# Pacing the GpSimd queue's indirect gathers and scatters with waits on their own completion semaphores

A Trainium2 kernel in raw Bass, reviewed for correctness before it was run.

## The reference

~~~python
import numpy as np
import jax
import jax.numpy as jnp
def _softmax(x, axis=-1):
    return jax.nn.softmax(x, axis=axis)
def _gelu(x):
    return jax.nn.gelu(x, approximate=True)
def _silu(x):
    return jax.nn.silu(x)
def _sigmoid(x):
    return jax.nn.sigmoid(x)
def _layernorm(x, axis=-1, eps=1e-05):
    m = jnp.mean(x, axis=axis, keepdims=True)
    v = jnp.var(x, axis=axis, keepdims=True)
    return (x - m) / jnp.sqrt(v + eps)
def _scatter_add(tgt, idx, src, axis=0):
    return tgt.at[idx].add(src)
def _segment_sum(src, seg, n):
    return jax.ops.segment_sum(src, seg, n)
kernel_name = 'mk_gnn_resnorm_d2_gnn_r8_118ed0'
def setup_inputs(seed: int=0):
    np.random.seed(seed)
    _w = jnp.asarray
    def _rec_inputs():
        import jax
        import jax.numpy as jnp
        _gk = jax.random.key(seed)
        x = -0.0002117 + 1 * jax.random.normal(jax.random.fold_in(_gk, 1), (6250, 256), jnp.float32)
        _s = jax.random.randint(jax.random.fold_in(_gk, 2), (50000,), 0, 6250, jnp.int32)
        _d = jax.random.randint(jax.random.fold_in(_gk, 3), (50000,), 0, 6250, jnp.int32)
        _loop = jnp.arange(6250, dtype=jnp.int32)
        src = jnp.concatenate([_s, _d, _loop])
        dst = jnp.concatenate([_d, _s, _loop])
        _o = jnp.argsort(dst, stable=True)
        src = src[_o]
        dst = dst[_o]
        edge_weight = jax.random.uniform(jax.random.fold_in(_gk, 13), (106250,), jnp.float32, 0.0, 0.999998)
        edge_weight_n2 = jax.random.uniform(jax.random.fold_in(_gk, 14), (106250,), jnp.float32, 0.0, 0.999998)
        return (x, src, dst, edge_weight, edge_weight_n2)
    x, src, dst, edge_weight, edge_weight_n2 = _rec_inputs()
    def _L0_gnn_setup():
        import jax, jax.numpy as jnp
        import numpy as np
        N_NODES = 12500
        N_EDGES = 100000
        DIM = 256
        EPS = 1e-05
        key = jax.random.key(seed)
        ks = jax.random.split(key, 12)
        H = DIM
        s = 1.0 / np.sqrt(H)
        s2 = 1.0 / np.sqrt(2 * H)
        return {'feat': jax.random.normal(ks[0], (N_NODES, DIM), dtype=jnp.float32), 'src': jax.random.randint(ks[1], (N_EDGES,), 0, N_NODES, dtype=jnp.int32), 'dst': jax.random.randint(ks[2], (N_EDGES,), 0, N_NODES, dtype=jnp.int32), 'iw': jax.random.uniform(ks[3], (N_EDGES,), dtype=jnp.float32), 'ow': jax.random.uniform(ks[4], (N_EDGES,), dtype=jnp.float32), 'gamma': jnp.ones((DIM,), jnp.float32), 'beta': jnp.zeros((DIM,), jnp.float32), 'W_in': jax.random.uniform(ks[5], (H, H), jnp.float32, -s, s), 'b_in': jax.random.uniform(ks[6], (H,), jnp.float32, -s, s), 'W_out': jax.random.uniform(ks[7], (H, H), jnp.float32, -s, s), 'b_out': jax.random.uniform(ks[8], (H,), jnp.float32, -s, s), 'W_x2i': jax.random.uniform(ks[9], (2 * H, 2 * H), jnp.float32, -s2, s2), 'b_x2i': jax.random.uniform(ks[10], (2 * H,), jnp.float32, -s2, s2), 'W_h2h': jax.random.uniform(ks[11], (H, 2 * H), jnp.float32, -s, s)}
    _L0_gnn_all = _L0_gnn_setup()
    _L0_gnn_in = {k: v for k, v in _L0_gnn_all.items() if k in ('gamma', 'beta', 'W_in', 'b_in', 'W_out', 'b_out', 'W_x2i', 'b_x2i', 'W_h2h')}
    del _L0_gnn_all
    def _L1_gnn_setup():
        import jax, jax.numpy as jnp
        import numpy as np
        N = 12500
        E = 400000
        F_IN = 256
        F_OUT = 256
        def _spmm(edge_index, edge_weight, x, n):
            dst, src = (edge_index[0], edge_index[1])
            msg = edge_weight[:, None] * x[src]
            return jax.ops.segment_sum(msg, dst, num_segments=n)
        key = jax.random.key(seed)
        k1, k2, k3, k4, k5 = jax.random.split(key, 5)
        feature = jax.random.normal(k1, (N, F_IN), dtype=jnp.float32)
        edge_index = jax.random.randint(k2, (2, E), 0, N)
        edge_weight = jax.random.uniform(k3, (E,), dtype=jnp.float32)
        stdv = 1.0 / np.sqrt(F_OUT)
        weight = jax.random.uniform(k4, (F_IN, F_OUT), dtype=jnp.float32, minval=-stdv, maxval=stdv)
        bias = jax.random.uniform(k5, (F_OUT,), dtype=jnp.float32, minval=-stdv, maxval=stdv)
        return {'feature': feature, 'edge_weight': edge_weight, 'weight': weight, 'bias': bias, 'edge_index': edge_index, 'mode': 2}
    _L1_gnn_all = _L1_gnn_setup()
    _L1_gnn_in = {k: v for k, v in _L1_gnn_all.items() if k in ('weight', 'bias')}
    del _L1_gnn_all
    return {'x': x, 'src': src, 'dst': dst, 'edge_weight': edge_weight, 'edge_weight_n2': edge_weight_n2, 'L0_gnn_gamma': _L0_gnn_in['gamma'], 'L0_gnn_beta': _L0_gnn_in['beta'], 'L0_gnn_W_in': _L0_gnn_in['W_in'], 'L0_gnn_b_in': _L0_gnn_in['b_in'], 'L0_gnn_W_out': _L0_gnn_in['W_out'], 'L0_gnn_b_out': _L0_gnn_in['b_out'], 'L0_gnn_W_x2i': _L0_gnn_in['W_x2i'], 'L0_gnn_b_x2i': _L0_gnn_in['b_x2i'], 'L0_gnn_W_h2h': _L0_gnn_in['W_h2h'], 'L1_gnn_weight': _L1_gnn_in['weight'], 'L1_gnn_bias': _L1_gnn_in['bias']}
def reference(x, src, dst, edge_weight, edge_weight_n2, L0_gnn_gamma, L0_gnn_beta, L0_gnn_W_in, L0_gnn_b_in, L0_gnn_W_out, L0_gnn_b_out, L0_gnn_W_x2i, L0_gnn_b_x2i, L0_gnn_W_h2h, L1_gnn_weight, L1_gnn_bias):
    import jax
    import jax.numpy as jnp
    def _L0_gnn_ref(feat, src, dst, iw, ow, gamma, beta, W_in, b_in, W_out, b_out, W_x2i, b_x2i, W_h2h):
        import jax, jax.numpy as jnp
        import numpy as np
        N_NODES = 12500
        N_EDGES = 100000
        DIM = 256
        EPS = 1e-05
        N = feat.shape[0]
        num_steps = 1
        mean = jnp.mean(feat, axis=0)
        var = jnp.var(feat, axis=0)
        h = (feat - mean) * jax.lax.rsqrt(var + EPS) * gamma + beta
        for _ in range(num_steps):
            feat_in = h @ W_in + b_in
            feat_out = h @ W_out + b_out
            a_in = jax.ops.segment_sum(feat_in[src] * iw[:, None], dst, num_segments=N)
            a_out = jax.ops.segment_sum(feat_out[dst] * ow[:, None], src, num_segments=N)
            a = jnp.concatenate((a_in, a_out), axis=1)
            xi = a @ W_x2i + b_x2i
            hh = h @ W_h2h
            i_i, i_n = jnp.split(xi, 2, axis=1)
            h_i, h_n = jnp.split(hh, 2, axis=1)
            input_gate = jax.nn.sigmoid(i_i + h_i)
            new_gate = jnp.tanh(i_n + h_n)
            h = new_gate + input_gate * (h - new_gate)
        return h
    def _L1_gnn_ref(feature, edge_weight, weight, bias, edge_index, mode):
        import jax, jax.numpy as jnp
        import numpy as np
        N = 12500
        E = 400000
        F_IN = 256
        F_OUT = 256
        def _spmm(edge_index, edge_weight, x, n):
            dst, src = (edge_index[0], edge_index[1])
            msg = edge_weight[:, None] * x[src]
            return jax.ops.segment_sum(msg, dst, num_segments=n)
        if mode in (1, 2):
            feature = feature - jnp.mean(feature, axis=0, keepdims=True)
        if mode == 2:
            std = jnp.std(feature, axis=0, ddof=1) + 0.0001
            feature = feature / std
        support = _spmm(edge_index, edge_weight, feature, feature.shape[0])
        output = support @ weight
        return output + bias
    edge_index = jnp.stack([src, dst])
    x = _layernorm(x + _L0_gnn_ref(x, src, dst, edge_weight, edge_weight_n2, L0_gnn_gamma, L0_gnn_beta, L0_gnn_W_in, L0_gnn_b_in, L0_gnn_W_out, L0_gnn_b_out, L0_gnn_W_x2i, L0_gnn_b_x2i, L0_gnn_W_h2h), axis=-1)
    x = _layernorm(x + _L1_gnn_ref(x, edge_weight, L1_gnn_weight, L1_gnn_bias, edge_index, 2), axis=-1)
    return x
_drawn_inputs = setup_inputs
def setup_inputs(seed=0):
    import zlib
    import numpy as np
    out = dict(_drawn_inputs(seed))
    spreads = {'L0_gnn_gamma': (1.0, 0.2), 'L0_gnn_beta': (0.0, 0.1)}
    factors = {'L0_gnn_b_x2i': 8.0}
    for name, (base, spread) in spreads.items():
        noise = np.random.default_rng([zlib.crc32(name.encode()), seed]).standard_normal(out[name].shape)
        drawn = base * np.exp(spread * noise) if base else spread * noise
        out[name] = jnp.asarray(drawn.astype(out[name].dtype))
    for name, factor in factors.items():
        out[name] = (out[name] * factor).astype(out[name].dtype)
    return out
~~~

## The kernel before

This version passed the check below.

Parts that the change does not touch are left out, as marked.

~~~python
import concourse.bass as bass
import concourse.mybir as mybir
from contextlib import ExitStack
P = 128
N, D, E = 6250, 256, 106250
NT = -(-N // P)
NTP = NT + 1
FULL = N // P
TAIL = N - FULL * P
CPG = 4
GE = CPG * P
NG = -(-(E // GE + NT) // 8) * 8
NG_PLAIN = -(-(-(-E // GE)) // 8) * 8
NC = NG * CPG
NM = NG_PLAIN * CPG
NX = NC - NM
UR = 256
NU = E // UR + NT
RW = 4
SUMS = 258
MW = 260
MROWS = NG * GE
SPAN = 6
SPANS = FULL // SPAN
FIRST = 20
GATES = 3
RING = 4
LAST_ROWS = 8
LAST_HOTS = 6
LAST_SUMS = 4
PARTS = E // GE + NT
GATHERED = NG_PLAIN
FREED = GATHERED - LAST_ROWS
UNIT_BITS = 9
FIRST_END = E // GE
EPS = 1e-5
# ... lines 37 to 39 left out
ALU = mybir.AluOpType
ACT = mybir.ActivationFunctionType
AX = mybir.AxisListType
# ... lines 43 to 63 left out
def gnn_program(nc, x, src, dst, edge_weight, edge_weight_n2, gamma, beta, w_in, b_in, w_out, b_out,
                w_x2i, b_x2i, w_h2h, w_l1, b_l1, out):
    ctx = ExitStack()
    with ctx:
        def sb(name, shape, dt=F32):
            return ctx.enter_context(nc.sbuf_tensor(name, shape, dt))
        def dram(name, shape, dt=F32):
            return nc.dram_tensor(name, shape, dt, kind="Internal").ap()
        class Semaphores(dict):
            def __missing__(self, name):
                self[name] = ctx.enter_context(nc.semaphore(name))
                return self[name]
        S = Semaphores()
# ... lines 77 to 84 left out
        X_AT = RING * CPG * MW + 2 * NC
        COLUMNS_W = 4 * D + 7 * NC
# ... lines 87 to 117 left out
        BACK_W = 2 * CPG * PARTS
# ... lines 119 to 183 left out
        last_hot = [hot[:, k, :, :] for k in range(2)] + [area(hot_at + 2304 + k * GE, [CPG, P]) for k in range(LAST_HOTS - 2)]
        last_rows = arena[:, BACK_W:BACK_W + LAST_ROWS * CPG * D].rearrange("p (k c) -> p k c", k=LAST_ROWS)
        assert LAST_ROWS & LAST_ROWS - 1 == 0 and BACK_W <= 4 * D + NC and BACK_W + LAST_ROWS * CPG * D <= COLUMNS_W + 2048
        assert PARTS % (4 * RING) == 0 and PARTS <= NG
        slot_row = low_tab[0:1, 0:PARTS]
# ... lines 189 to 202 left out
        def bank(name, n=1):
            return ctx.enter_context(nc.psum_tensor(name, [P, n * 2 * D], F32))
# ... lines 205 to 215 left out
        PLAIN, ALL = NG_PLAIN // RING, NG // RING
        PAIRS = NU // 2
# ... lines 218 to 220 left out
        PACKED = NTP // 2
        LOW_BITS, WIN_BITS = 13, 6
        RANKED = 14
        CLEARED = 2 * NTP // 5
        BASES_T = 5
        LAST = PARTS
        LAST_TURNS = LAST // RING
        LOADS_W = 9 * 16
        STATS = FULL // 2 + 1
        SUMMED = FULL // (2 * RING)
        SQUARED = SUMMED + 1 + FULL // 4
        SHIFTS = SQUARED + 5
        XPAIRS = FULL // 2
        X_SHIFT = 1 + XPAIRS // RING
        PREP = RANKED
        BATCHES = -(-NT // RING)
        TURN_LAG, WEIGH_LAG, FINAL_LAG = 2, 3, 4
# ... lines 238 to 241 left out
        def finals_of(g, lag):
            return [t for t in range(NT) if min(whole_by(t) + lag, LAST) == g]
        def batch(b):
            return range(b * RING, min((b + 1) * RING, NT))
        message_units = messages.rearrange("(n p j) c -> n p (j c)", p=P, j=UR // P)
        def units_of(engine, q):
            v = engine.value_load(pair_row[0:1, bass.ds(q, 1)]).with_bounds(min_val=0, max_val=(NU - NT) * (1 + (1 << UNIT_BITS)))
            return [(v & ((1 << UNIT_BITS) - 1)).with_bounds(min_val=0, max_val=NU - NT),
                    (v >> UNIT_BITS).with_bounds(min_val=0, max_val=NU - NT)]
        def scales_of(g):
            return [b for b in range(BATCHES) if batch(b)[-1] in finals_of(g - 1, FINAL_LAG)]
        block = ctx.enter_context(nc.Block())
        @block.sync
        def _(sp):
            sp.wait_ge(S["pads_set"], 1)
            full2 = (E - P * GE) // GE
            even = full2 // 16 * 16
            for a, to, loaded in edges:
                v = to.rearrange("p (h q) -> p h q", h=2)
                rows = a[0:(P + full2) * GE].rearrange("(g q) -> g q", q=GE)
                sp.dma_start(v[:, 0, :], rows[0:P, :]).then_inc(S[loaded], 16)
                sp.dma_start(v[0:even, 1, :], rows[P:P + even, :]).then_inc(S[loaded], 16)
            sp.wait_ge(S["flagged"], 1)
            general = nc.sync.value_load(flag[0:1, 0:1], min_val=0, max_val=1)
            with sp.If(general):
                sp.wait_ge(S["re_empty"], 1)
                for g in range(NG // 16):
                    sp.dma_start(records[g * 16 * GE:(g + 1) * 16 * GE, :].rearrange("(p q) k -> p (q k)", p=P),
                                 rec[:, 0:16 * GE // P, :].rearrange("p q k -> p (q k)")).then_inc(S["re_cleared"], 16)
                sp.wait_ge(S["re_put"], 16 * NC)
                rv = records.rearrange("(h g q) k -> h g (q k)", h=2, q=GE)
                for hh in range(2):
                    sp.dma_start(reload[:, hh, :, :].rearrange("p q k -> p (q k)"), rv[hh]).then_inc(S["re_loaded"], 16)
            sp.wait_ge(S["lows"], 1)
            sp.dma_start(group_row.rearrange("(h g) -> g h", h=2), dlowi[:, :],
                         allow_slow_non_contiguous=True).then_inc(S["low_tabs"], 16)
            sp.wait_ge(S["low_tabs"], 16)
            sp.dma_start(low_tab[:, :], row_view(group_row)).then_inc(S["low_tabs"], 16)
            sp.wait_ge(S["low_tabs"], 32)
            def x_load(q, s):
                sp.dma_start(xs[:, s, :].rearrange("p (t d) -> p t d", t=2),
                             x[2 * q * P:(2 * q + 2) * P, :].rearrange("(t p) d -> p t d", p=P)).then_inc(S[f"xs_loaded{s}"], 16)
            sp.dma_start(xt[0:TAIL, :], x[FULL * P:N, :]).then_inc(S["xt_loaded"], 16)
            for q in range(XPAIRS):
                need(sp, S["x_used"], q - RING + 1)
                x_load(q, q % RING)
            for q in range(XPAIRS):
                need(sp, S["x_used"], XPAIRS - RING + q + 1 if q < RING else 0)
                need(sp, S["x_sq_used"], q - RING + 1)
                x_load(q, q % RING)
            sp.wait_ge(S["const_made"], 1)
            sp.dma_start(const_rows.rearrange("(o k) n -> o (k n)", o=1), const_row.rearrange("p k n -> p (k n)")).then_inc(S["const_moved"], 16)
            sp.wait_ge(S["const_moved"], 16)
            def out_loads(g, s):
                need(sp, S["out_mm"], g - RING + 1)
                r = nc.sync.value_load(low_tab[0:1, bass.ds(g, 1)]).with_bounds(min_val=0, max_val=N - P)
                sp.dma_start(tab[:, s, :], x[bass.ds(r, P), :]).then_inc(S[f"out_load{s}"], 16)
            def out_turn(i, first=False):
                for s in range(RING):
                    out_loads(RING * i + s, s)
                    if first and s == 1:
                        sp.wait_ge(S["prep_mm"], 4)
                        sp.dma_start(cx, x[0:P, :]).then_inc(S["cx_loaded"], 16)
                        sp.wait_ge(S["slots_ready"], 1)
                        sp.dma_start(in_w_row.rearrange("p (k d) -> p k d", d=D),
                                     zeros[0:1, :, 0:D].broadcast_to([1, NTP * P // D, D])).then_inc(S["row_cleared"], 16)
                    if s == (3 if first else 2) and is_tile(i):
                        sp.wait_ge(S["c_h"], i + 1)
                        sp.wait_ge(S["c_turned"], i + 1)
                        if isinstance(i, int) and i + 1 == FULL:
                            sp.dma_start(cx[0:TAIL, :], x[FULL * P:N, :]).then_inc(S["cx_loaded"], 16)
                        elif is_tile(i + 1):
                            sp.dma_start(cx, x[bass.ds((i + 1) * P, P), :]).then_inc(S["cx_loaded"], 16)
                    if s == 3 and is_tile(i):
                        sp.wait_ge(S["c_sum"], i + 1)
                        sp.dma_start(gate_rows[bass.ds(i * P, P), :], cg).then_inc(S["c_stored"], 16)
            out_turn(0, first=True)
            for i in range(1, FULL - 1):
                out_turn(i)
            for i in range(FULL - 1, PLAIN):
                out_turn(i)
            with sp.If(general):
                with sp.Fori(PLAIN, ALL) as i:
                    for s in range(RING):
                        out_loads(RING * i + s, s)
            for k in range(RING):
                sp.wait_ge(S[f"sent{k}"], 16 * CPG * PLAIN)
            with sp.If(general):
                for k in range(RING):
                    sp.wait_ge(S[f"sent{k}"], 16 * CPG * ALL)
            def back_load(q, k):
                need(sp, S["back_mm"], 2 * (q - RING + 1))
                need(sp, S["back_kept"], 2 * (q - RING + 1))
                units = units_of(nc.sync, q)
                for u in range(2):
                    sp.dma_start(pair[:, k, 2 * u:2 * u + 2, :].rearrange("p j c -> p (j c)"),
                                 message_units[bass.ds(units[u], 1), :, :].rearrange("o p c -> p (o c)")).then_inc(S[f"back_load{k}"], 16)
            for k in range(RING):
                back_load(k, k)
            for i in range(1, PAIRS // RING):
                for k in range(RING):
                    back_load(RING * i + k, k)
            def gates_load(t, s):
                need(sp, S["gate_sums"], t - GATES + 1)
                need(sp, S["xn_made"], t - GATES + 1)
                sp.dma_start(gates_in[:, s, 0:3 * D], gate_rows[bass.ds(t * P, P), :]).then_inc(S[f"gates_load{s}"], 16)
                if isinstance(t, int) and t == FULL:
                    sp.dma_start(gates_in[0:TAIL, s, 3 * D:4 * D], x[FULL * P:N, :]).then_inc(S[f"gates_load{s}"], 16)
                else:
                    sp.dma_start(gates_in[:, s, 3 * D:4 * D], x[bass.ds(t * P, P), :]).then_inc(S[f"gates_load{s}"], 16)
            sp.wait_ge(S["w_turned"], 1)
            sp.dma_start(w1[:, :, :], w_l1.rearrange("(k p) n -> p k n", p=P)).then_inc(S["weights"], 16)
            sp.dma_start(b1_b[:, :], row_view(b_l1).broadcast_to([P, D])).then_inc(S["weights"], 16)
            sp.wait_ge(S["c_stored"], 16 * NT)
            sp.wait_ge(S["sums_done"], 1)
            sp.dma_start(const_b.rearrange("p k n -> p (k n)"),
                         const_rows.rearrange("(o k) n -> o (k n)", o=1).broadcast_to([P, 4 * D])).then_inc(S["const_moved"], 16)
            def x1_store(k, n=SPAN):
                sp.wait_ge(S["x1_made"], k * SPAN + n)
                sp.dma_start(x1_table[bass.ds(k * (SPAN * P), n * P), :].rearrange("(t p) d -> p t d", p=P),
                             node_c[:, bass.ds(k * SPAN, n), 0:D]).then_inc(S["x1_stored"], 16)
            for t in range(3 * SPAN):
                gates_load(t, t % GATES)
            with sp.Fori(3, SPANS) as i:
                for s in range(SPAN):
                    gates_load(SPAN * i + s, s % GATES)
                    if s == SPAN - 1:
                        x1_store(i - 3)
            gates_load(FULL, 0)
            for k in range(SPANS - 3, SPANS - 1):
                x1_store(k)
            x1_store(SPANS - 1, SPAN + 1)
            for g in range(GATHERED):
                sp.wait_ge(S[f"second_rows{g % LAST_ROWS}"], (g // LAST_ROWS + 1) * 16 * CPG)
                sp.sem_inc(S["second_landed"], 1)
                if 0 <= g - 3 < FREED:
                    done = nc.sync.value_load(free_row[0:1, g - 3:g - 2], min_val=1, max_val=LAST)
                    sp.wait_ge(S["second_mm"], done)
                    sp.sem_inc(S["second_freed"], 1)
            sp.wait_ge(S["result_stored0"], 16 * (BATCHES // 2 + 2))
            sp.wait_ge(S["result_stored1"], 16 * (BATCHES // 2))
        @block.gpsimd
        def _(pool):
            link = Chain(pool, S["constants"])
            nc.gpsimd.memset(ones[:, :], 1.0)
            link(nc.gpsimd.memset(ident[:, :], 0.0))
            link(nc.gpsimd.affine_select(out=ident[:, :], in_=ident[:, :], compare_op=ALU.not_equal, fill=1.0,
                                         base=0, pattern=[[-1, P]], channel_multiplier=1))
            link(nc.gpsimd.affine_select(out=upper[:, :], in_=ones[:, :], compare_op=ALU.is_gt, fill=0.0,
                                         base=0, pattern=[[1, P]], channel_multiplier=-1))
            nc.gpsimd.memset(zeros[:, :, :], 0.0)
            nc.gpsimd.memset(eps_c[:, :], EPS)
            nc.gpsimd.iota(iota[:, :], [[1, P]], base=0, channel_multiplier=0, allow_small_or_imprecise_dtypes=True)
            nc.gpsimd.iota(iota_u, [[UR, NU]], base=0, channel_multiplier=0, allow_small_or_imprecise_dtypes=True)
            nc.gpsimd.iota(pcol[:, :], [[0, 1]], base=0, channel_multiplier=1, allow_small_or_imprecise_dtypes=True)
            nc.gpsimd.iota(iota_w[:, :], [[1, NTP]], base=0, channel_multiplier=0,
                           allow_small_or_imprecise_dtypes=True).then_inc(S["constants"], 2)
            pool.wait_ge(S["flagged"], 1)
            general = nc.gpsimd.value_load(flag[0:1, 0:1], min_val=0, max_val=1)
            with pool.If(general):
                pool.wait_ge(S["re_cleared"], 16 * (NG // 16))
                with pool.Fori(0, NC // RING) as i:
                    pool.wait_ge(S["re_staged"], i + 1)
                    pool.sem_inc(S["may"], 1)
                    for j in range(RING):
                        nc.gpsimd.indirect_dma_start(
                            out=records, out_offset=bass.IndirectOffsetOnAxis(ap=stage[:, j, 0:1], axis=0),
                            in_=rec_put[:, j, :], in_offset=None, bounds_check=NG * GE - 1, oob_is_err=False).then_inc(S["re_put"], 16)
            def gather(s, ids):
                for j in range(CPG):
                    nc.gpsimd.indirect_dma_start(
                        out=big[:, s, j, 0:D], out_offset=None, in_=x,
                        in_offset=bass.IndirectOffsetOnAxis(ap=ids[:, j:j + 1], axis=0)).then_inc(S[f"in_rows{s}"], 16)
            def scatter(s, ids):
                for j in range(CPG):
                    nc.gpsimd.indirect_dma_start(
                        out=messages, out_offset=bass.IndirectOffsetOnAxis(ap=ids[:, j:j + 1], axis=0),
                        in_=big[:, s, j, :], in_offset=None).then_inc(S[f"sent{s}"], 16)
            def of_group(table, g):
                return table[:, g * CPG:(g + 1) * CPG]
            pool.wait_ge(S["sources_made"], 1)
            for g in range(RING * FIRST):
                if g >= RING:
                    pool.wait_ge(S["in_mm"], g - RING + 1)
                gather(g % RING, of_group(src_id, g))
            pool.wait_ge(S["slots_ready"], 1)
            for g in range(NG_PLAIN):
                pool.wait_ge(S["out_msg"], g + 1)
                pool.wait_ge(S["out_carried"], g + 1)
                scatter(g % RING, of_group(slot, g))
            with pool.If(general):
                with pool.Fori(PLAIN, ALL) as i:
                    for s in range(RING):
                        pool.wait_ge(S["out_msg"], RING * i + s + 1)
                        pool.wait_ge(S["out_carried"], RING * i + s + 1)
                        pool.sem_inc(S["may"], 1)
                        scatter(s, stage[:, s, :])
                for k in range(RING):
                    pool.wait_ge(S[f"sent{k}"], 16 * CPG * ALL)
            for g in range(RING * FIRST, NG_PLAIN):
                if g < RING * (FIRST + 1):
                    pool.wait_ge(S[f"sent{g % RING}"], 16 * CPG * PLAIN)
                else:
                    pool.wait_ge(S["in_mm"], g - RING + 1)
                gather(g % RING, of_group(src_id, g))
            with pool.If(general):
                with pool.Fori(PLAIN, ALL) as i:
                    for s in range(RING):
                        pool.wait_ge(S["in_staged"], RING * (i - PLAIN) + s + 1)
                        pool.sem_inc(S["may"], 1)
                        gather(s, stage[:, s, :])
            def x_and_new(t, s):
                pool.wait_ge(S["gates_made"], t + 1)
                need(pool, S["e_y"], t - 1)
                pool.sem_inc(S["may"], 1)
                new = gb[:, s % 2, D:2 * D]
                nc.gpsimd.tensor_tensor(hn[:, s % 2, :], gates_in[:, s % GATES, 2 * D:3 * D], new, ALU.subtract).then_inc(S["hn_made"], 1)
                nc.gpsimd.tensor_tensor(xn[:, s % 2, :], new, gates_in[:, s % GATES, 3 * D:4 * D], ALU.add).then_inc(S["xn_made"], 1)
                y = tile_of(node_c, t)
                pool.wait_ge(S["hn_made"], t + 1)
                nc.gpsimd.tensor_tensor(y, hn[:, s % 2, :], gb[:, s % 2, 0:D], ALU.mult).then_inc(S["e_m"], 1)
                pool.wait_ge(S["xn_made"], t + 1)
                pool.wait_ge(S["e_m"], t + 1)
                pool.sem_inc(S["may"], 1)
                nc.gpsimd.tensor_tensor(y, y, xn[:, s % 2, :], ALU.add).then_inc(S["e_y"], 1)
            over_tiles(pool, x_and_new, turn=SPAN)
            pool.wait_ge(S["x1_stored"], 16 * SPANS)
            pool.sem_inc(S["may"], 1)
            pool.wait_ge(S["back_kept"], 2 * PAIRS)
            pool.sem_inc(S["may"], 1)
            for g in range(GATHERED):
                k = g % LAST_ROWS
                if g >= LAST_ROWS:
                    pool.wait_ge(S["second_freed"], g - LAST_ROWS + 1)
                for j in range(CPG):
                    nc.gpsimd.indirect_dma_start(
                        out=last_rows[:, (g + 1) % LAST_ROWS, j * D:(j + 1) * D], out_offset=None, in_=x1_table,
                        in_offset=bass.IndirectOffsetOnAxis(ap=back_id[:, g * CPG + j:g * CPG + j + 1], axis=0)).then_inc(S[f"second_rows{k}"], 16)
        @block.scalar
        def _(act):
            full2 = (E - P * GE) // GE
            rest = E - (P + full2) * GE
            act.wait_ge(S["pads_set"], 1)
            even = full2 // 16 * 16
            for a, to, loaded in edges:
                v = to.rearrange("p (h q) -> p h q", h=2)
                act.dma_start(v[even:full2, 1, :],
                              a[(P + even) * GE:(P + full2) * GE].rearrange("(g q) -> g q", q=GE)).then_inc(S[loaded], 16)
                act.dma_start(v[full2:full2 + 1, 1, 0:rest],
                              a[(P + full2) * GE:E].rearrange("(g q) -> g q", g=1)).then_inc(S[loaded], 16)
            act.wait_ge(S["constants"], 5)
            nc.scalar.activation(node_a[:, CLEARED:NTP, :], zeros[:, :, 0:D].broadcast_to([P, NTP - CLEARED, D]),
                                 ACT.Copy).then_inc(S["sums_cleared"], 1)
            act.wait_ge(S["weight_loaded"], 16 * 8)
            for d, s in ((wio[:, :, 0:D], w_in.rearrange("(k p) n -> p k n", p=P)),
                         (wio[:, :, D:2 * D], w_out.rearrange("(k p) n -> p k n", p=P)),
                         (wx[:, :, :], w_x2i.rearrange("(k p) n -> p k n", p=P)),
                         (wh[:, :, :], w_h2h.rearrange("(k p) n -> p k n", p=P)),
                         (gamma_b[:, :], row_view(gamma).broadcast_to([P, D])),
                         (beta_b[:, :], row_view(beta).broadcast_to([P, D])),
                         (bio_b[:, 0:D], row_view(b_in).broadcast_to([P, D])),
                         (bio_b[:, D:2 * D], row_view(b_out).broadcast_to([P, D])),
                         (bx_b, row_view(b_x2i).broadcast_to([P, 2 * D]))):
                act.dma_start(d, s).then_inc(S["weights"], 16)
            act.wait_ge(S["flagged"], 1)
            general = nc.scalar.value_load(flag[0:1, 0:1], min_val=0, max_val=1)
            def x_square(q, s, p=P, n=2):
                act.wait_ge(S["x_shifted"], q + 1)
                act.sem_inc(S["may"], 1)
                nc.scalar.activation(xs[0:p, s, 0:n * D], xs[0:p, s, 0:n * D], ACT.Square).then_inc(S["x_sq"], 1)
            def in_scale(i, s):
                act.wait_ge(S[f"in_rows{s}"], (i + 1) * 16 * CPG)
                for j in range(CPG):
                    last = nc.scalar.activation(big[:, s, j, 0:D], big[:, s, j, 0:D], ACT.Copy,
                                                scale=carried[:, bass.ds((RING * i + s) * CPG + j, 1), 1])
                last.then_inc(S["in_scaled"], 1)
            def scale_turn(i):
                for s in range(RING):
                    in_scale(i, s)
            for n in range(4):
                act.wait_ge(S["weights_turned"], n + 1)
                to = carried[:, n % 2 * NC // 2:(n % 2 + 1) * NC // 2, 1 - n // 2]
                nc.scalar.activation(to.rearrange("p (g j) -> p g j", j=CPG), ps[4 + n % 2][:, :].rearrange("p (j g) -> p g j", j=CPG),
                                     ACT.Copy).then_inc(S["weights_copied"], 1)
            act.wait_ge(S["weights_copied"], 4)
            scale_turn(0)
            act.wait_ge(S["lows"], 1)
            nc.scalar.activation(ident_lines, ident[:, :], ACT.Copy)
            nc.scalar.activation(place_lines, raw_place, ACT.Copy).then_inc(S["weights_copied"], 1)
            for i in range(1, X_SHIFT):
                scale_turn(i)
            for i in range(X_SHIFT, X_SHIFT + XPAIRS // RING):
                for s in range(RING):
                    in_scale(i, s)
                    x_square(RING * (i - X_SHIFT) + s, s)
            x_square(XPAIRS, 0, TAIL, 1)
            scale_turn(X_SHIFT + XPAIRS // RING)
            act.wait_ge(S["x_var"], 1)
            nc.scalar.activation(scale_b[:, :], scale_b[:, :], ACT.Sqrt, bias=eps_c[:, :]).then_inc(S["x_var"], 1)
            for i in range(RANKED, PREP + 2):
                scale_turn(i)
            def weights_turned():
                act.wait_ge(S["prep_mm"], 1)
                nc.scalar.activation(w_t[:, 0:4, :], ps[3][:, :].rearrange("p (k n) -> p k n", k=4), ACT.Copy)
                nc.scalar.activation(w_t[:, 4:8, :], ps[0][:, :].rearrange("p (k n) -> p k n", k=4), ACT.Copy).then_inc(S["prep_out"], 1)
            def biases_turned():
                act.wait_ge(S["prep_mm"], 2)
                nc.scalar.activation(bio_t, ps[1][:, :].rearrange("p (k n) -> p k n", k=4), ACT.Copy).then_inc(S["prep_out"], 1)
            def constants():
                act.wait_ge(S["prep_mm"], 3)
                act.wait_ge(S["x_sq_used"], XPAIRS + 1)
                for k in range(2):
                    last = nc.scalar.activation(const_row[:, k, :], ps[2 * k][0:1, :], ACT.Copy)
                last.then_inc(S["const_made"], 1)
            for n, step in ((2, weights_turned), (3, biases_turned), (4, constants)):
                for s in range(RING):
                    in_scale(PREP + n, s)
                    if s == 1:
                        step()
            for i in range(PREP + 5, FIRST - 1):
                scale_turn(i)
            for s in range(RING - 1):
                in_scale(FIRST - 1, s)
            def out_messages(i, s):
                g = RING * i + s
                act.wait_ge(S["out_mm"], g + 1)
                need(act, S[f"sent{s}"], i * 16 * CPG)
                for j in range(CPG):
                    b = ps[2 * (s % 2) + j // 2]
                    last = nc.scalar.activation(big[:, s, j, 0:D], b[:, (j % 2) * D:(j % 2 + 1) * D], ACT.Copy,
                                                scale=carried[:, bass.ds(g * CPG + j, 1), 0])
                last.then_inc(S["out_msg"], 1)
            def out_turn(i, tiles, first=False):
                for s in range(RING):
                    if not (first and s < 2):
                        out_messages(i, s)
                    if s == 0 and tiles:
                        act.wait_ge(S["c_turned"], i + 1)
                        need(act, S["c_mm"], i)
                        nc.scalar.activation(ct, ps[4][:, D:2 * D], ACT.Copy).then_inc(S["c_out"], 1)
            out_messages(0, 0)
            in_scale(FIRST - 1, RING - 1)
            out_messages(0, 1)
            out_turn(0, True, first=True)
            for i in range(1, NT):
                out_turn(i, True)
            for i in range(NT, PLAIN):
                out_turn(i, False)
            with act.If(general):
                with act.Fori(PLAIN, ALL) as i:
                    out_turn(i, False)
            def keep(q, k):
                v = nc.scalar.value_load(two_dests[0:1, bass.ds(q, 1)]).with_bounds(min_val=0, max_val=(CPG // 2 * PARTS - 1) * (1 + (1 << UNIT_BITS)))
                to = [(v & ((1 << UNIT_BITS) - 1)).with_bounds(min_val=0, max_val=CPG // 2 * PARTS - 1),
                      (v >> UNIT_BITS).with_bounds(min_val=0, max_val=CPG // 2 * PARTS - 1)]
                units = units_of(nc.scalar, q)
                act.wait_ge(S["back_rel"], q + 1)
                for u in range(2):
                    need(act, S["back_kept"], 2 * q + u)
                    nc.scalar.activation(back_ids[:, bass.ds(units[u], 1), :].rearrange("p o j -> p (o j)"),
                                         pair[:, k, 2 * u:2 * u + 2, D + 3], ACT.Copy)
                    nc.scalar.activation(back_units[:, bass.ds(to[u], 1), :, :].rearrange("p o j k -> p (o j) k"),
                                         pair[:, k, 2 * u:2 * u + 2, D + 1:D + 3], ACT.Copy).then_inc(S["back_kept"], 1)
            back_units = back.rearrange("p (n j) k -> p n j k", j=2)
            back_ids = back_id.rearrange("p (n j) -> p n j", j=2)
            act.wait_ge(S["w_turned"], 1)
            act.wait_ge(S["back_load0"], 32)
            nc.scalar.activation(columns[:, 0:BACK_W].rearrange("p (a b) -> p a b", b=D),
                                 zeros[:, :, 0:D].broadcast_to([P, BACK_W // D, D]), ACT.Copy).then_inc(S["back_cleared"], 1)
            act.wait_ge(S["back_cleared"], 1)
            for g in range(RING * FIRST, NG_PLAIN):
                in_scale(g // RING, g % RING)
                for q in pairs_of(g):
                    keep(q, q % RING)
            with act.If(general):
                with act.Fori(PLAIN, ALL) as i:
                    scale_turn(i)
            act.wait_ge(S["back_kept"], 2 * PAIRS)
            act.wait_ge(S["sums_done"], 1)
            def gates_step(t, s):
                r = 1 - s
                if is_tile(t):
                    need(act, S["e_turned"], t - 1)
                    act.sem_inc(S["may"], 1)
                    nc.scalar.activation(node_rows[:, s, :], tile_of(node_c, t), ACT.Copy).then_inc(S["e_rows"], 1)
                if is_tile(t - 1):
                    need(act, S["e_mm"], t - 2)
                    nc.scalar.activation(st[:, r, 0:2, :], in_sums[:, :, bass.ds((t - 1) * P, P)], ACT.Copy)
                    act.wait_ge(S["e_turned"], t)
                    nc.scalar.activation(st[:, r, 2:4, :], halves(ps[r][:, 0:D]), ACT.Copy).then_inc(S["e_out"], 1)
                if is_tile(t - 3):
                    act.wait_ge(S["gate_sums"], t - 2)
                    need(act, S["e_m"], t - 4)
                    need(act, S["xn_made"], t - 4)
                    nc.scalar.activation(gb[:, r, 0:D], ub[:, r, 0:D], ACT.Sigmoid)
                    nc.scalar.activation(gb[:, r, D:2 * D], ub[:, r, D:2 * D], ACT.Tanh).then_inc(S["gates_made"], 1)
                    nc.scalar.activation(in_sums[:, :, bass.ds((t - 3) * P, P)], halves(zeros[:, 0, 0:D]), ACT.Copy).then_inc(S["in_cleared"], 1)
            def deviation(k, n=SPAN):
                act.wait_ge(S["y_stats"], k + 1)
                act.sem_inc(S["may"], 1)
                nc.scalar.activation(rstd_all[:, bass.ds(k * SPAN, n)], mv_all[:, bass.ds(k * SPAN, n), 1], ACT.Sqrt,
                                     bias=eps_c[:, :]).then_inc(S["y_dev"], 1)
            for t in range(2 * SPAN):
                gates_step(t, t % 2)
            with act.Fori(2, SPANS) as i:
                for s in range(SPAN):
                    gates_step(SPAN * i + s, s % 2)
                    if s == 1:
                        deviation(i - 2)
            for t in range(FULL, FULL + 4):
                gates_step(t, t % 2)
                if t == FULL + 1:
                    deviation(SPANS - 2)
            deviation(SPANS - 1, SPAN + 1)
            def square_pair(k, s, p=P, n=2):
                act.wait_ge(S["x1_shifted"], k + 1)
                nc.scalar.activation(shifted[0:p, s, 0:n * D], shifted[0:p, s, 0:n * D], ACT.Square).then_inc(S["x1_sq"], 1)
            for i in range(0, FULL // 4):
                for s in range(2):
                    square_pair(2 * i + s, s)
            square_pair(FULL // 2, 0, TAIL, 1)
            act.wait_ge(S["d_var"], 1)
            nc.scalar.activation(scale_b[:, :], scale_b[:, :], ACT.Sqrt).then_inc(S["d_var"], 1)
            def last_deviation(b):
# ... lines 666 to 704 left out
        def _(pe):
# ... lines 706 to 955 left out
            def second_turn(i, after=None):
                for s in range(RING):
# ... lines 958 to 960 left out
                    rows = nc.tensor.value_load(slot_row[0:1, g:g + 1], min_val=1, max_val=GATHERED)
                    k = (rows & (LAST_ROWS - 1)).with_bounds(min_val=0, max_val=LAST_ROWS - 1)
                    pe.wait_ge(S["second_landed"], rows)
                    need(pe, S["second_added"], g - LAST_SUMS + 1)
# ... lines 965 to 1025 left out
        def _(dve):
            link = Chain(dve, S["dve_chain"])
            V = nc.vector
# ... lines 1029 to 1305 left out
            RANKS_X = 3 * (X_SHIFT - 1)
# ... lines 1307 to 1414 left out
            def out_hots(i, s, numbers=numbers_out, hots=None):
# ... lines 1416 to 1419 left out
                V.tensor_scalar(hot_flat(h) if hots is None else hots, spread[:, :], pcol[:, :], None, ALU.is_equal).then_inc(S["out_hot"], 1)
                need(dve, S[f"sent{s}"], i * 16 * CPG)
                carry = V.tensor_copy(big[:, s, :, D:D + RW], carried[:, bass.ds(g * CPG, CPG), :])
                if staged_turn(i):
# ... lines 1424 to 1482 left out
            with dve.If(general):
# ... lines 1484 to 1503 left out
                for k in range(RING):
                    dve.wait_ge(S[f"sent{k}"], 16 * CPG * ALL)
            dve.wait_ge(S["w_added"], NG_PLAIN)
            dve.sem_inc(S["w_summed"], 1)
# ... lines 1508 to 1826 left out
_INS = ["x", "src", "dst", "edge_weight", "edge_weight_n2", "L0_gnn_gamma", "L0_gnn_beta", "L0_gnn_W_in",
        "L0_gnn_b_in", "L0_gnn_W_out", "L0_gnn_b_out", "L0_gnn_W_x2i", "L0_gnn_b_x2i", "L0_gnn_W_h2h",
        "L1_gnn_weight", "L1_gnn_bias"]
def kernel(**inputs):
# ... lines 1831 to 1836 left out
    for name in _INS:
        a = _np.ascontiguousarray(inputs[name])
        arrays[f"in_{name}"] = a
        args.append(nc.dram_tensor(f"in_{name}", a.shape, _mybir.dt.from_np(a.dtype), kind="ExternalInput").ap())
    args.append(nc.dram_tensor("out_0", (N, D), _mybir.dt.float32, kind="ExternalOutput").ap())
# ... lines 1842 to 1845 left out
~~~

## The change

The change limits how many indirect DMAs the GpSimd queue has outstanding in the first loop of the first layer's row gathers, the plain message scatters and the second layer's row gathers. After a group's `CPG` transfers are issued, the queue waits until all but one transfer's worth of completions on that slot's semaphore has arrived. This keeps the software descriptor ring shallow while one transfer can still overlap the issue of the next group. The data hand-offs to the other engines keep their existing waits.

~~~diff
--- before.py
+++ after.py
@@ -423,13 +423,15 @@
             for g in range(RING * FIRST):
                 if g >= RING:
                     pool.wait_ge(S["in_mm"], g - RING + 1)
                 gather(g % RING, of_group(src_id, g))
+                pool.wait_ge(S[f"in_rows{g % RING}"], (g // RING * CPG + CPG - 1) * 16)
             pool.wait_ge(S["slots_ready"], 1)
             for g in range(NG_PLAIN):
                 pool.wait_ge(S["out_msg"], g + 1)
                 pool.wait_ge(S["out_carried"], g + 1)
                 scatter(g % RING, of_group(slot, g))
+                pool.wait_ge(S[f"sent{g % RING}"], (g // RING * CPG + CPG - 1) * 16)
             with pool.If(general):
                 with pool.Fori(PLAIN, ALL) as i:
                     for s in range(RING):
                         pool.wait_ge(S["out_msg"], RING * i + s + 1)
@@ -476,8 +478,9 @@
                 for j in range(CPG):
                     nc.gpsimd.indirect_dma_start(
                         out=last_rows[:, (g + 1) % LAST_ROWS, j * D:(j + 1) * D], out_offset=None, in_=x1_table,
                         in_offset=bass.IndirectOffsetOnAxis(ap=back_id[:, g * CPG + j:g * CPG + j + 1], axis=0)).then_inc(S[f"second_rows{k}"], 16)
+                pool.wait_ge(S[f"second_rows{k}"], (g // LAST_ROWS * CPG + CPG - 1) * 16)
         @block.scalar
         def _(act):
             full2 = (E - P * GE) // GE
             rest = E - (P + full2) * GE
~~~

## The check

The check is the build for the chip, then a run in the instruction-level simulator with its race detector on. The run must end, and the outputs must be finite and agree with the reference within bounds. The ways it can end:

A. it passes
B. a data race: two accesses to the same memory (SBUF, PSUM or DRAM) that nothing orders, a PSUM bank conflict among them
C. a semaphore race: a wait that different increments can meet, or an increment or clear that is not ordered with a wait and can change what the wait sees
D. deadlock or hang: instructions wait on each other for ever, whether the build finds the cycle, the simulator stops, or the run times out
E. NaN or inf turns up in an output or on the way
F. wrong values: finite, but they differ from the reference by more than the check allows
G. a read of memory that was never written or still holds another tile's data, or an access out of bounds
H. the build refuses the kernel: no space, an operand or instruction that the hardware rules do not allow, or a check of the builder such as low-precision accumulation
I. the chip stops the program with an error

## The review, before the run

**What is added.** There are three waits on the Pool queue, each straight after a group of `CPG = 4` indirect DMAs that add 16 each to one slot semaphore. No buffer, index, operand or consumer wait changes.

**Counts, first gather.** For group g, let s = g % 4 and i = g // 4. Before `gather`, `pool.wait_ge(S["in_mm"], g - RING + 1)` shows that group g-4 was consumed, and its consumer waited for the full `i * 16 * CPG` of that round. So `in_rows{s}` stands at exactly 64·i when the four DMAs go out. The new threshold is 64·i + 48 and the final value is 64·i + 64. For g = 0 these are 0, 48 and 64.

**Counts, scatter.** `need(act, S[f"sent{s}"], i * 16 * CPG)` precedes the `out_msg` increment that Pool waits on, so `sent{s}` starts at 64·i. The new wait is again at start + 48.

**Counts, second gather.** `second_freed` is raised by SP only after SP's waits on `second_rows` for earlier groups. With eight slot semaphores, group g starts at 64·(g // 8). The new wait is again at start + 48.

**Deadlock.** Each wait needs only DMAs that Pool has already issued, and those need nothing further from any engine. The total reaches 64 and the threshold is 48, so every wait ends. Pool issues later groups later, but nothing those transfers depend on sits behind the new waits. Closed.

**Data races.** Readers still wait for the full count: ACT `in_scale` on `(i + 1) * 16 * CPG`, SP on `(g // LAST_ROWS + 1) * 16 * CPG`, and the writers of `big` on `i * 16 * CPG`. Pool touches no gathered data after the new waits. No byte depends on the value 48, so the values computed cannot change. Closed.

**Semaphore discipline.** This is the doubtful place. When Pool waits for start + 48, four DMAs are in flight on one semaphore and each adds 16. Nothing orders their completions. The Trainium skill's page on DMA bandwidth and descriptors says that transfers issued on one queue are spread over up to 16 engines and are not completed in FIFO order. It also says that two in flight on one semaphore can fill each other's count.

So 48 can be met by DMAs 0, 1, 2, by 0, 1, 3, by any other three, or on the chip by partial counts from all four. The fourth increment is not ordered with the wait: it may land before or after it. That is a wait which different increments can meet, even though only pacing hangs on it.

**How the old code treats this.** Outside the `general` path, every visible DMA wait in the old code falls where all outstanding increments on its semaphore are needed. Loads kept in flight together have one semaphore per slot: `xs_loaded{s}`, `out_load{s}`, `gates_load{s}`, `back_load{k}`. Pairs on one semaphore are waited for together. SP even turns eight `second_rows` semaphores into the ordered counter `second_landed` by waiting for full rounds. `low_tabs` and `const_moved` are drained to 16 before the next DMA is issued. The new waits are the first visible ones at a partial count of concurrent DMAs.

A threshold of `(g // RING + 1) * CPG * 16` would be unambiguous. The `CPG - 1` form would be clean only if the detector treated one GpSimd queue's completions as ordered. The first occurrence is g = 0 of the first gather: `in_rows0 >= 48` with four +16 increments outstanding.

**Others.** Shapes, dtypes, PSUM banks, numerics and uninitialised reads are untouched. The build sees only ordinary waits with constant values.

**Least trust.** The line `pool.wait_ge(S[f"in_rows{g % RING}"], (g // RING * CPG + CPG - 1) * 16)` deserves the least, along with its two siblings.

Chances: A 24%, B 2%, C 69%, D 2%, E 0.5%, F 0.5%, G 0.5%, H 1%, I 0.5%.

Forecast: C

## The result

The version failed with a semaphore race.

~~~text
SemaphoreRace: Pool (I-9254) waits for semaphore $169 in_rows0 >= 48, which can be met by Pool (I-9242) (incremented it to 16), Pool (I-9245) (incremented it to 32), Pool (I-9248) (incremented it to 48) and also by Pool (I-9245) (incremented it to 32), Pool (I-9248) (incremented it to 48), Pool (I-9251) (incremented it to 64): on hardware the wait may pass after either.
~~~

## The repair

A later version passed the same check. Against the failing version:

~~~diff
--- before.py
+++ after.py
@@ -401,42 +401,44 @@
             with pool.If(general):
                 pool.wait_ge(S["re_cleared"], 16 * (NG // 16))
                 with pool.Fori(0, NC // RING) as i:
                     pool.wait_ge(S["re_staged"], i + 1)
                     pool.sem_inc(S["may"], 1)
                     for j in range(RING):
                         nc.gpsimd.indirect_dma_start(
                             out=records, out_offset=bass.IndirectOffsetOnAxis(ap=stage[:, j, 0:1], axis=0),
                             in_=rec_put[:, j, :], in_offset=None, bounds_check=NG * GE - 1, oob_is_err=False).then_inc(S["re_put"], 16)
-            def gather(s, ids):
+            def gather(s, ids, paced=None):
                 for j in range(CPG):
+                    if paced and j == 1:
+                        pool.wait_ge(S[f"in_rows{(s - 1) % RING}"], paced * 16 * CPG)
                     nc.gpsimd.indirect_dma_start(
                         out=big[:, s, j, 0:D], out_offset=None, in_=x,
                         in_offset=bass.IndirectOffsetOnAxis(ap=ids[:, j:j + 1], axis=0)).then_inc(S[f"in_rows{s}"], 16)
-            def scatter(s, ids):
+            def scatter(s, ids, paced=None):
                 for j in range(CPG):
+                    if paced and j == 1:
+                        pool.wait_ge(S[f"sent{(s - 1) % RING}"], paced * 16 * CPG)
                     nc.gpsimd.indirect_dma_start(
                         out=messages, out_offset=bass.IndirectOffsetOnAxis(ap=ids[:, j:j + 1], axis=0),
                         in_=big[:, s, j, :], in_offset=None).then_inc(S[f"sent{s}"], 16)
             def of_group(table, g):
                 return table[:, g * CPG:(g + 1) * CPG]
             pool.wait_ge(S["sources_made"], 1)
             for g in range(RING * FIRST):
                 if g >= RING:
                     pool.wait_ge(S["in_mm"], g - RING + 1)
-                gather(g % RING, of_group(src_id, g))
-                pool.wait_ge(S[f"in_rows{g % RING}"], (g // RING * CPG + CPG - 1) * 16)
+                gather(g % RING, of_group(src_id, g), (g - 1) // RING + 1)
             pool.wait_ge(S["slots_ready"], 1)
             for g in range(NG_PLAIN):
                 pool.wait_ge(S["out_msg"], g + 1)
                 pool.wait_ge(S["out_carried"], g + 1)
-                scatter(g % RING, of_group(slot, g))
-                pool.wait_ge(S[f"sent{g % RING}"], (g // RING * CPG + CPG - 1) * 16)
+                scatter(g % RING, of_group(slot, g), (g - 1) // RING + 1)
             with pool.If(general):
                 with pool.Fori(PLAIN, ALL) as i:
                     for s in range(RING):
                         pool.wait_ge(S["out_msg"], RING * i + s + 1)
                         pool.wait_ge(S["out_carried"], RING * i + s + 1)
                         pool.sem_inc(S["may"], 1)
                         scatter(s, stage[:, s, :])
                 for k in range(RING):
                     pool.wait_ge(S[f"sent{k}"], 16 * CPG * ALL)
@@ -470,22 +472,23 @@
             pool.wait_ge(S["x1_stored"], 16 * SPANS)
             pool.sem_inc(S["may"], 1)
             pool.wait_ge(S["back_kept"], 2 * PAIRS)
             pool.sem_inc(S["may"], 1)
             for g in range(GATHERED):
                 k = g % LAST_ROWS
                 if g >= LAST_ROWS:
                     pool.wait_ge(S["second_freed"], g - LAST_ROWS + 1)
                 for j in range(CPG):
+                    if g and j == 1:
+                        pool.wait_ge(S[f"second_rows{(g - 1) % LAST_ROWS}"], ((g - 1) // LAST_ROWS + 1) * 16 * CPG)
                     nc.gpsimd.indirect_dma_start(
                         out=last_rows[:, (g + 1) % LAST_ROWS, j * D:(j + 1) * D], out_offset=None, in_=x1_table,
                         in_offset=bass.IndirectOffsetOnAxis(ap=back_id[:, g * CPG + j:g * CPG + j + 1], axis=0)).then_inc(S[f"second_rows{k}"], 16)
-                pool.wait_ge(S[f"second_rows{k}"], (g // LAST_ROWS * CPG + CPG - 1) * 16)
         @block.scalar
         def _(act):
             full2 = (E - P * GE) // GE
             rest = E - (P + full2) * GE
             act.wait_ge(S["pads_set"], 1)
             even = full2 // 16 * 16
             for a, to, loaded in edges:
                 v = to.rearrange("p (h q) -> p h q", h=2)
                 act.dma_start(v[even:full2, 1, :],
~~~

## Which parts matter

Each of these was run through the same check:

- the repair without its part at lines 479 to 479 (from `nc.gpsimd.indirect_dma_start(`) of the failing version: passed the check
- the repair without its part at lines 432 to 433 (from `scatter(g % RING, of_group(slot, g))`) of the failing version: failed with a semaphore race ("SemaphoreRace: Pool (I-10372) waits for semaphore $132 sent0 >= 48, which can be met by Pool (I-10360) (incremented it to 16), Pool (I-10363) (incremented it to 32), Pool (I-10366) (incremented it to 48) and also by Pool (I-10363) (incremented it to 32), Pool (I-10366) (incremented it to 48), Pool (I-10369) (incremented it to 64): on hardware the wait may pass after either.")
- the repair without its part at lines 482 to 482 (from `pool.wait_ge(S[f"second_rows{k}"], (g // LAST_ROWS * CPG + CPG - 1) * `) of the failing version: failed with a semaphore race ("SemaphoreRace: Pool (I-15521) waits for semaphore $152 second_rows0 >= 48, which can be met by Pool (I-15509) (incremented it to 16), Pool (I-15512) (incremented it to 32), Pool (I-15515) (incremented it to 48) and also by Pool (I-15512) (incremented it to 32), Pool (I-15515) (incremented it to 48), Pool (I-15518) (incremented it to 64): on hardware the wait may pass after either.")
- only the part of the repair at lines 410 to 412 (from `def gather(s, ids):`) of the failing version: failed with a semaphore race, as before
- only the part of the repair at lines 415 to 417 (from `def scatter(s, ids):`) of the failing version: failed with a semaphore race, as before
- only the part of the repair at lines 479 to 479 (from `nc.gpsimd.indirect_dma_start(`) of the failing version: failed with a semaphore race, as before

## Why

**The fault.** The failing version adds three waits of one form, for example `pool.wait_ge(S[f"in_rows{g % RING}"], (g // RING * CPG + CPG - 1) * 16)`. Each asks for three increments of 16 while four are outstanding on the same semaphore.

**The arithmetic.** `gather` issues `CPG = 4` indirect DMAs, each with `.then_inc(S[f"in_rows{s}"], 16)`. Only slot 0 uses `in_rows0`, and the threshold is 48 only when `g // RING` is 0, so the message concerns g = 0.

The semaphore starts at 0. I-9242, I-9245, I-9248 and I-9251 are the four increments, and I-9254 is the wait. The first three bring it to 48, which meets the wait. The tool also lets the last three meet it, with I-9242 not among them. The wait therefore does not determine which transfers have finished, and the tool reports that as a semaphore race.

The same holds for the other two waits. `sent0 >= 48` in the scatter and `second_rows0 >= 48` in the second gather are both g = 0 of their loops, again with four increments of 16 on one slot. Runs with those waits left in place reported exactly these two.

**What the repair does.** It deletes the three waits. In their place it waits, after the first DMA of group g, for the full count of the previous group's slot.

In the first loop, the argument for `paced`, `(g - 1) // RING + 1`, gives 0 for g = 0, so there is no wait. It gives 1 for g = 1 (`in_rows0 >= 64`), 1 for g = 4 (`in_rows3 >= 64`) and 2 for g = 5 (`in_rows0 >= 128`). All four increments of that round are needed, and the next round on that slot has not been issued, so only one set can meet the wait. The one DMA already issued for group g counts on a different semaphore.

The intended pacing survives. After the repair's wait, only the first DMA of group g may be outstanding in that loop, and the next wait comes after four more DMAs. The failing version aimed at the same bound, but partial counts from all four DMAs could meet its wait on a chip.

**Which parts matter.**
- Keeping the old scatter wait (repair without lines 432 to 433) failed on `sent0`. Keeping the old second-gather wait (without line 482) failed on `second_rows0`. Those waits could not stay as they were.
- Both of those runs included the changed first gather, and neither reported `in_rows0`. That replacement therefore removed the original message.
- The new `def gather` or `def scatter` alone changed nothing, because the old waits were still there.
- The new wait in the second gather (line 479) is not needed for the check: the repair without it passed. It only restores pacing there.

For the second gather, then, deleting the wait is enough. By the same reasoning the new waits in `gather` and `scatter` serve pacing rather than the check.

This is a cure and not a silencing. The ambiguous waits are gone, and each new wait has one meaning.

**Not settled.** The tool names two sets of increments, and whether it considers others is not shown. Each printed message names one wait, so whether later trips would be reported separately is not shown. No run measures whether the pacing is needed at all.

## On a chip

Probably no wrong values: the three waits only pace the Pool queue, and the visible users of the buffers, such as `in_scale` and SP's `second_rows` waits, ask for full counts. The ambiguity itself is real, because the Trainium skill's "DMA: Bandwidth & Descriptors" says that DMAs in flight on one semaphore can fill each other's count, so 48 need not mean that three transfers are done and the bound on outstanding work is looser than it looks. This rests on that page and the visible code; nothing was run on a chip.

## The review in hindsight

The review was right. The step that decided it was setting the threshold against the outstanding total on one semaphore: start + 48 with four increments of 16 in flight, so that "48 can be met by DMAs 0, 1, 2, by 0, 1, 3, by any other three". It also named the first occurrence, `in_rows0 >= 48` at g = 0, which is the wait in the tool's message.

It separated two questions that are easily merged. It closed data races and wrong values because readers wait for full counts, and still treated the wait itself as faulty although "only pacing hangs on it".

The comparison with the older code, where outside the `general` path the visible DMA waits need every increment then outstanding, helped to show that the new form was foreign to the visible code. The threshold it offered, `(g // RING + 1) * CPG * 16` on the same slot, would drain the group fully. The repair uses full counts too, but on the previous slot, which keeps one transfer in flight.

## What to carry to other kernels

When a change adds a wait on a DMA semaphore, compare the threshold with everything that may be in flight on that semaphore at that point. If fewer increments are needed than are outstanding and nothing orders those increments, different transfers can meet the wait, and the check refused such a wait here even though no visible data depended on it. To pace a queue while keeping one transfer in flight, one way is to wait for the full count of an earlier group on its own semaphore, as the repair does; check that no later DMA on that semaphore has been issued by then. One issuing queue does not order the completions of its DMAs.
